# A change to a kernel

A Trainium2 kernel in raw Bass. Each change is traced through the code before it is run; then its result is given, and at the end why.

## The inputs

The reference program's inputs, by name, type and shape:

~~~text
x: float32 [8, 512, 256]
ctx_1024: float32 [8, 64, 256]
mask_BxS2_bf1: bool [8, 64]
mask_Bx1x1xS2_ff1: float32 [8, 1, 1, 64]
mask_SxS2_ik1: int32 [512, 64]
g_xattn: float32 [4]
g_ffn: float32 [4]
L0_xattn_Wq: float32 [256, 256]
L0_xattn_bq: float32 [256]
L0_xattn_Wkv: float32 [256, 512]
L0_xattn_bkv: float32 [512]
L0_xattn_Wo: float32 [256, 256]
L0_xattn_bo: float32 [256]
L0_ffn_gamma_light: float32 [256]
L0_ffn_wq_light: float32 [256, 512]
L0_ffn_wkv_light: float32 [256, 1024]
L0_ffn_wo_light: float32 [512, 256]
L0_ffn_q_routing_token: float32 [256]
L0_ffn_kv_routing_token: float32 [256]
L0_ffn_gamma_heavy: float32 [256]
L0_ffn_wq_heavy: float32 [256, 512]
L0_ffn_wkv_heavy: float32 [1024, 256]
L0_ffn_wo_heavy: float32 [512, 256]
L1_xattn_Wq: float32 [256, 256]
L1_xattn_bq: float32 [256]
L1_xattn_Wk: float32 [256, 256]
L1_xattn_bk: float32 [256]
L1_xattn_Wv: float32 [256, 256]
L1_xattn_bv: float32 [256]
L1_xattn_Wo: float32 [256, 256]
L1_xattn_bo: float32 [256]
L1_ffn_ln_gamma: float32 [256]
L1_ffn_ln_beta: float32 [256]
L1_ffn_fc1_q: int32 [256, 1024]
L1_ffn_fc1_scales: float32 [2, 1024]
L1_ffn_fc1_bias: float32 [1024]
L1_ffn_fc2_q: int32 [1024, 256]
L1_ffn_fc2_scales: float32 [8, 256]
L1_ffn_fc2_bias: float32 [256]
L2_xattn_Wq: float32 [256, 256]
L2_xattn_bq: float32 [256]
L2_xattn_Wk: float32 [256, 256]
L2_xattn_bk: float32 [256]
L2_xattn_Wv: float32 [256, 256]
L2_xattn_bv: float32 [256]
L2_ffn_wf: float32 [256, 256]
L2_ffn_uf: float32 [256, 256]
L2_ffn_bf: float32 [256]
L2_ffn_wi: float32 [256, 256]
L2_ffn_ui: float32 [256, 256]
L2_ffn_bi: float32 [256]
L2_ffn_wc: float32 [256, 256]
L2_ffn_uc: float32 [256, 256]
L2_ffn_bc: float32 [256]
L2_ffn_wo: float32 [256, 256]
L2_ffn_uo: float32 [256, 256]
L2_ffn_bo: float32 [256]
L2_ffn_in_c: float32 [256]
L3_xattn_w_q: float32 [256, 256]
L3_xattn_b_q: float32 [256]
L3_xattn_w_k: float32 [256, 256]
L3_xattn_b_k: float32 [256]
L3_xattn_w_v: float32 [256, 256]
L3_xattn_b_v: float32 [256]
L3_xattn_w_o: float32 [256, 256]
L3_xattn_b_o: float32 [256]
L3_ffn_gate_w: float32 [8, 256]
L3_ffn_rms_w: float32 [256]
L3_ffn_W1: float32 [8, 704, 256]
L3_ffn_W2: float32 [8, 704, 256]
L3_ffn_W3: float32 [8, 256, 704]
~~~

## The kernel

This version passes the check below. Parts that the changes do not touch are left out, as marked.

~~~python
from contextlib import ExitStack
from math import exp
import concourse.bass as bass
from concourse import mybir
import numpy as np
F32 = mybir.dt.float32
BF16 = mybir.dt.bfloat16
I32 = mybir.dt.int32
U8 = mybir.dt.uint8
ALU = mybir.AluOpType
ACT = mybir.ActivationFunctionType
AX_X = mybir.AxisListType.X
P = 128
B, S, D = 8, 512, 256
TB = S // P
NT = B * TB
KD = D // P
SC = 64
# ... lines 19 to 21 left out
G = 4
GR = P // G
# ... lines 24 to 26 left out
NE, DE = 8, 704
KE = -(-DE // P)
HE = DE // 2
# ... lines 30 to 65 left out
def constant_columns():
    at, cols = 0, {}
# ... lines 68 to 73 left out
CONST_AT, CONST_N = constant_columns()
W_N, A_N = 9216, 17100
def runs(numbers):
    out = []
    for n in sorted(numbers):
        if out and out[-1][1] == n:
            out[-1][1] = n + 1
        else:
            out.append([n, n + 1])
    return out
class Carver:
    def __init__(self, tensor, first, end):
        self.tensor, self.at, self.end = tensor, first, end
    def take(self, *shape):
        n = 1
        for s in shape:
            n *= s
        ap = self.tensor[:, self.at:self.at + n]
        self.at += n
        assert self.at <= self.end, (self.at, self.end)
        if len(shape) == 2:
            ap = ap.rearrange("p (a b) -> p a b", b=shape[1])
        elif len(shape) == 3:
            ap = ap.rearrange("p (a b c) -> p a b c", b=shape[1], c=shape[2])
        elif len(shape) == 4:
            ap = ap.rearrange("p (a b c d) -> p a b c d", b=shape[1], c=shape[2], d=shape[3])
        return ap
class Order:
    def __init__(self, eng, sem):
        self.eng, self.sem, self.base, self.k, self.i, self.per = eng, sem, 0, 0, None, 0
    def mark(self, ins):
        ins.then_inc(self.sem, 1)
        self.k += 1
    def turn(self, i, per):
        self.base, self.i, self.per, self.k = self.base + self.k, i, per, 0
    def end(self, turns):
        assert self.k == self.per, (self.k, self.per)
        self.base, self.i, self.k = self.base + turns * self.per, None, 0
    def settle(self, back=0):
        v = self.base + self.k - back
        self.eng.wait_ge(self.sem, v if self.i is None else self.i * self.per + v)
class Names:
    pass
def flamingo_kernel(nc, T, out, stages):
    ctx = ExitStack()
    with ctx:
# ... lines 120 to 123 left out
        numbers, handles, clears = [[], []], [[], []], []
        def stage_sems(k):
# ... lines 126 to 128 left out
            handles[k % 2] = held = [nc.alloc_semaphore(name=f"held{k}_{num}", num=num) for num in numbers[k % 2]]
            taken = []
            def take(name):
                if len(taken) < len(held):
                    num = held[len(taken)].num
                    nc.release_semaphore(held[len(taken)])
                    held[len(taken)] = nc.alloc_semaphore(name=name, num=num)
                else:
                    held.append(nc.alloc_semaphore(name=name))
                taken.append(held[len(taken)].num)
                numbers[k % 2] = taken
                return held[len(taken) - 1]
            return take
        x_all = sb("x_all", [P, NT + TB, D])
# ... lines 143 to 151 left out
        mean_var = sb("mean_var", [P, TB, 2])
        var_eps = sb("var_eps", [P, TB])
        rstd = sb("rstd", [P, TB])
        moe_small = sb("moe_small", [P, MOE_N])
        PS = ctx.enter_context(nc.psum_tensor("PS", [P, 8, 512], F32))
        def const(name, rows=P):
            at, n = CONST_AT[name]
# ... lines 159 to 167 left out
        x_updated = sem("x_updated")
        zeros_ready = sem("zeros_ready")
        sems_cleared = sem("sems_cleared")
# ... lines 171 to 175 left out
        plans = []
        for k, name in enumerate(stages):
            s = Names()
            s.name, s.k = name, k
            s.previous = plans[-1] if plans else None
            if plans:
                plans[-1].next = s
            half = STAGES.index(name) % 2
            s.w = Carver(mem, half * W_N, (half + 1) * W_N)
            s.a = Carver(mem, 2 * W_N, 2 * W_N + A_N)
            s.mem = mem
# ... lines 187 to 192 stand in the diff
            s.gate_out = tg[:, 7:8]
            s.gate = tg[:, STAGES.index(name) // 2 + 4 * (STAGES.index(name) % 2):][:, 0:1]
            stage, s.own_sem = stage_sems(k), sem
            s.var_ready, s.rstd_ready, s.ln_ready, s.xnT_psum, s.xnT_ready = (
                stage(f"{name}_{n}") for n in ("var_ready", "rstd_ready", "ln_ready", "xnT_psum", "xnT_ready"))
# ... lines 198 to 201 left out
            plans.append(s)
        block = ctx.enter_context(nc.Block())
        def dve_layernorm(dve, order, s, i, last_read=None):
            for t in range(TB):
                order.mark(dve.bn_stats(stats[:, t, :], x_all[:, i * TB + t, :]))
            order.settle()
            dve.sem_inc(spare, 1)
# ... lines 209 to 211 left out
            dve.tensor_scalar(var_eps[:], mean_var[:, :, 1], LN_EPS, None, ALU.add).then_inc(s.var_ready, 1)
            dve.wait_ge(s.rstd_ready, i + 1)
            dve.wait_ge(s.xnT_psum, KD * i)
            if last_read is not None:
                dve.wait_ge(*last_read)
            for t in range(TB):
                dve.tensor_scalar(xn[:, t, :], x_all[:, i * TB + t, :], mean_var[:, t, 0:1], rstd[:, t:t + 1],
                                  ALU.subtract, ALU.mult).then_inc(s.ln_ready, 1)
        def ln_stats(dve, order, i, t):
            order.mark(dve.bn_stats(stats[:, t, :], x_all[:, i * TB + t, :]))
        def ln_variance(dve, order, s):
            order.settle()
            dve.sem_inc(spare, 1)
            for t in range(TB):
                order.mark(dve.bn_aggr(mean_var[:, t, :], stats[:, t, :]))
            order.settle()
            dve.tensor_scalar(var_eps[:], mean_var[:, :, 1], LN_EPS, None, ALU.add).then_inc(s.var_ready, 1)
        def ln_apply(dve, s, i):
            dve.wait_ge(s.rstd_ready, i + 1)
            dve.wait_ge(s.xnT_psum, KD * i)
            for t in range(TB):
                dve.tensor_scalar(xn[:, t, :], x_all[:, i * TB + t, :], mean_var[:, t, 0:1], rstd[:, t:t + 1],
# ... lines 234 to 240 stand in the diff
            if s.k == 0:
                eng.wait_ge(ctx_ready, 2 * KD)
            if s.k > 0 and plans[s.k - 1].looks_ahead:
                eng.wait_ge(plans[s.k - 1].xnT_ready, KD * (B + 1))
        def pool_rstd(pool, s, i):
            pool.wait_ge(s.var_ready, i + 1)
            nc.gpsimd.tensor_tensor(rstd[:], var_eps[:], minus_half[:], ALU.pow).then_inc(s.rstd_ready, 1)
        def pe_transpose_xn(pe, s, i, banks=(0, 1), src=None, ready=None):
            src = xn if src is None else src
            for k in range(KD):
                for t in range(TB):
                    if k == 0:
                        pe.wait_ge(ready or s.ln_ready, TB * i + t + 1)
                    last = nc.tensor.transpose(PS[:, banks[k], t * P:(t + 1) * P], src[:, t, k * P:(k + 1) * P], ident)
                last.then_inc(s.xnT_psum, 1)
        def act_copy_xnT(act, s, i, banks=(0, 1)):
            for k in range(KD):
                act.wait_ge(s.xnT_psum, KD * i + k + 1)
                nc.scalar.activation(xnT[:, k, :], PS[:, banks[k], :], ACT.Copy).then_inc(s.xnT_ready, 1)
        env = Names()
        env.LN_MARKS, env.PS, env.act_copy_xnT, env.const = LN_MARKS, PS, act_copy_xnT, const
        env.ctx2T, env.dve_layernorm, env.ident, env.mean_var = ctx2T, dve_layernorm, ident, mean_var
        env.minus_half, env.nc, env.ones_bf = minus_half, nc, ones_bf
        env.pe_transpose_xn, env.pool_rstd, env.rstd, env.spare = pe_transpose_xn, pool_rstd, rstd, spare
        env.stage_start, env.stats, env.var_eps, env.x_all = stage_start, stats, var_eps, x_all
        env.x_updated, env.xn, env.xnT, env.zeros_ready = x_updated, xn, xnT, zeros_ready
        env.x_loaded = x_loaded
# ... lines 268 to 282 stand in the diff
                    load_x(sp, 0)
                    for dst, src in s.loads:
# ... lines 285 to 287 left out
                for later in plans[k + 1:k + 2]:
                    for dst, src in later.first_loads:
                        sp.dma_start(dst, src).then_inc(later.keys_loaded, 16)
                    for dst, src in later.loads:
                        sp.dma_start(dst, src).then_inc(later.weights_loaded, 16)
                    if later.early_sync_program:
# ... lines 294 to 299 stand in the diff
            pool.wait_ge(pool_order, 1)
            order = Order(pool, pool_order)
            order.k = 1
            for s in plans:
# ... lines 304 to 306 left out
        def _(act):
# ... lines 308 to 314 left out
            nc.scalar.activation(tg[:], tg[:], ACT.Tanh).then_inc(gates_ready, 1)
            for k in range(KD):
                act.wait_ge(ctx_psum, k + 1)
                src = PS[:, k, :].rearrange("p (b s) -> p b s", s=SC)
                for e in range(2):
                    nc.scalar.activation(ctx2T[:, k, :, e * SC:(e + 1) * SC], src, ACT.Copy).then_inc(ctx_ready, 1)
# ... lines 321 to 324 left out
        def _(dve):
# ... lines 326 to 329 left out
            dve.sem_inc(zeros_ready, 1)
# ... lines 331 to 348 left out
def plan_xattn(s, T, sem, small):
    L = s.name[:2]
    s.rope, s.masked = L == "L0", L in ("L0", "L1")
    take = s.w.take
# ... lines 353 to 376 left out
    s.vbd = take(B, D)
    s.max, s.maxT = take(S), take(S)
# ... lines 379 to 388 stand in the diff
        s.mask_row = take(B * SC // 2).bitcast(BF16)
# ... lines 390 to 396 stand in the diff
        "den_psum", "recip_ready", "o_ready", "y_psum", "biased")}
    s.front = plan_routing(s, T, sem, small) if L == "L3" else None
    s.turns = B + 4 if s.front else B + 2
    s.units = plan_units(s, T, sem, small) if L == "L0" else None
    if s.units:
        s.sync_program = units_sync
# ... lines 403 to 409 stand in the diff
def all_turns(eng, turn, order=None, marks=0):
    turn(0, 0, first=True)
    with eng.Fori(0, (B - 2) // 2) as j:
# ... lines 413 to 416 left out
    if order is not None:
        order.end((B - 2) // 2)
    turn(B - 1, 1, ahead=False)
    turn(B, 0, ahead=False, drain=True)
BANK_O, BANK_DEN, BANK_M = 4, 5, 6
def xattn_pe(pe, e, s):
    PS, nc = e.PS, e.nc
# ... lines 424 to 441 left out
    def turn_xn(b, k):
        for t in range(TB):
            if k == 0:
                pe.wait_ge(s.ln_ready, TB * b + t + 1)
            last = nc.tensor.transpose(PS[:, BANK_M + k, t * P:(t + 1) * P], e.xn[:, t, k * P:(k + 1) * P], e.ident)
        last.then_inc(s.xnT_psum, 1)
    def query(b, f):
        pe.wait_ge(s.xnT_ready, KD * (b + 1))
# ... lines 450 to 496 left out
    def values(b, f):
# ... lines 498 to 501 left out
        for c in range(G):
            at = (G * f + c) * GR
# ... lines 504 to 548 left out
        nc.tensor.matmul(out, e.const("before"), m.picked[:, TB * NE:(2 * TB + 1) * NE], start=True, stop=False)
# ... lines 550 to 559 left out
    for n in range(s.turns):
        now, before, old, route, place = turn_of(s, n)
# ... lines 562 to 595 left out
        def banks_free():
# ... lines 597 to 601 left out
            else:
                wait_for(pe, e.x_updated, s.x_before + TB * min(n - 2, B) if n > 2 else 0)
# ... lines 604 to 639 left out
    u.sum, u.minus_mean, u.ssq, u.rstd, u.n2 = (c.take(NT) for _ in range(5))
# ... lines 641 to 643 left out
    u.end = c.at + S
    u.sems = {n: sem(f"{s.name}_unit_{n}") for n in ("summed", "mean", "squared", "scaled", "ready", "product", "dot", "dots")}
    u.stored = [sem(f"{s.name}_unit_stored{h}") for h in range(2)]
    return u
def units_sync(sp, e, s):
    u = s.units
    for b in range(EARLY_UNITS):
        if b == 3:
            sp.wait_ge(s.xnT_psum, KD * B)
# ... lines 653 to 656 left out
def unit_rows(act, e, u, b):
    act.wait_ge(u.sems["scaled"], b + 1)
    for t in range(TB):
        n = b * TB + t
        e.nc.scalar.activation(u.unit[:, b % 2, t, :], e.x_all[:, n, :], ACT.Identity, bias=u.shift[:, n:n + 1],
                             scale=u.scale[:, n:n + 1]).then_inc(u.sems["ready"], 1)
def sum_of_products(act, e, u, b):
    for t in range(TB):
        act.wait_ge(u.sems["product"], b + 1)
        tile = u.unit[:, b % 2, t, :]
        e.nc.scalar.activation(tile, tile, ACT.Copy, accum_out=u.raw[:, b * TB + t:b * TB + t + 1]).then_inc(u.sems["dot"], 1)
def product(pool, e, u, b):
    pool.wait_ge(u.stored[b % 2], 16 * (b // 2 + 1))
    tiles = u.unit[:, b % 2, :, :]
    e.nc.gpsimd.tensor_tensor(tiles, tiles, u.token.rearrange("p (o d) -> p o d", o=1).broadcast_to([P, TB, D]), ALU.mult)\
        .then_inc(u.sems["product"], 1)
def dots(pool, e, u, b):
    c = slice(b * TB, (b + 1) * TB)
    pool.wait_ge(u.sems["dot"], TB * (b + 1))
# ... lines 676 to 681 stand in the diff
        nc.scalar.activation(s.kT[:, f, :], PS[:, f, :], ACT.Identity, bias=s.bk[:, f:f + 1]).then_inc(s.sems["k_ready"], 1)
    def copy_xnT(b, k):
        act.wait_ge(s.xnT_psum, KD * b + k + 1)
        wait_for(act, s.sems["q_psum"], KD * b)
        nc.scalar.activation(e.xnT[:, k, :], PS[:, BANK_M + k, :], ACT.Copy).then_inc(s.xnT_ready, 1)
# ... lines 687 to 697 left out
    def copy_max(b):
        act.wait_ge(s.sems["maxT_psum"], b + 1)
        nc.scalar.activation(s.maxT, PS[:, BANK_DEN if s.front else BANK_M, :], ACT.Copy).then_inc(s.sems["maxT_ready"], 1)
# ... lines 701 to 711 left out
    def copy_lr(b):
        act.wait_ge(m.sems["lr_psum"], b + 1)
        wait_for(act, m.sems["picked"], b - 1)
        nc.scalar.activation(m.logits[:, b % 2, :], PS[:, BANK_M, 0:TB * NE], ACT.Copy).then_inc(m.sems["lr_ready"], 1)
    def copy_ranks(b):
        act.wait_ge(m.sems["ranks_psum"], b + 1)
        wait_for(act, m.sems["slots"], b - 1)
        nc.scalar.activation(m.ranks[:, b % 2, :], PS[:, BANK_DEN, 0:(TB + 1) * NE], ACT.Copy).then_inc(m.sems["ranks_ready"], 1)
# ... lines 720 to 730 left out
    def residual(b):
# ... lines 732 to 736 left out
        act.dma_start(m.T["out"][b * S:(b + 1) * S, :].rearrange("(t p) d -> p t d", p=P),
                      e.x_all[:, b * TB:(b + 1) * TB, :]).then_inc(m.out_stored, 16)
    def apply_norm(b):
        act.wait_ge(m.sems["xn_shift"], b + 1)
        wait_for(act, s.xnT_psum, KD * b)
        for t in range(TB):
            nc.scalar.activation(e.xn[:, t, :], e.x_all[:, b * TB + t, :], ACT.Identity,
                                 bias=m.xn_shift[:, b * TB + t:b * TB + t + 1], scale=s.rstd[:, b * TB + t:b * TB + t + 1]).then_inc(s.ln_ready, 1)
    u = s.units
    def unit_sums(b):
        act.wait_ge(e.x_updated, s.x_before + TB * (b + 1))
        wait_for(act, u.sems["dot"], TB * (b - 1))
        for t in range(TB):
            n = b * TB + t
            nc.scalar.activation(u.unit[:, b % 2, t, :], e.x_all[:, n, :], ACT.Copy, accum_out=u.sum[:, n:n + 1])\
                .then_inc(u.sems["summed"], 1)
    def unit_squares(b):
        act.wait_ge(u.sems["mean"], b + 1)
        for t in range(TB):
            n = b * TB + t
            nc.scalar.activation(u.unit[:, b % 2, t, :], e.x_all[:, n, :], ACT.Square, bias=u.minus_mean[:, n:n + 1],
                                 accum_out=u.ssq[:, n:n + 1]).then_inc(u.sems["squared"], 1)
    if m:
        apply_norm(0)
    for k in range(KD):
        copy_xnT(0, k)
    act.wait_ge(s.weights_loaded, 16 * len(s.loads))
    for f in range(KD):
# ... lines 765 to 781 stand in the diff
            unit_rows(act, e, u, n - 4)
        if route:
# ... lines 784 to 797 left out
        if route:
            ratios(n - 3)
            copy_ranks(n - 3)
# ... lines 801 to 809 stand in the diff
        for t in range(TB):
            order.mark(dve.bn_aggr(s.mean_var[:, b * TB + t, :], e.stats[:, t, :]))
        order.settle()
        c = slice(b * TB, (b + 1) * TB)
        dve.tensor_scalar(s.var_eps[:, c], s.mean_var[:, c, 1], LN_EPS, None, ALU.add).then_inc(s.var_ready, 1)
    def apply(b):
        dve.wait_ge(s.rstd_ready, b + 1)
        wait_for(dve, s.xnT_psum, KD * b)
        for t in range(TB):
# ... lines 819 to 824 stand in the diff
        order.mark(dve.tensor_scalar(s.keep, s.mask_u8 if s.rope else s.mask, 0.0, None, ALU.not_equal))
        order.mark(dve.tensor_scalar(s.bias_of_key, s.mask_of_key_u8 if s.rope else s.mask_of_key, 0.0, None, ALU.not_equal))
        order.mark(dve.memset(s.ones_row, 1.0))
# ... lines 828 to 855 left out
    dve.sem_inc(s.sems["keys"], 1)
# ... lines 857 to 888 left out
    def add_out(b):
        dve.wait_ge(s.sems["biased"], b + 1)
        for t in range(TB):
            dve.wait_ge(s.sems["y_psum"], 2 * b + t // 2 + 1)
            tile = e.x_all[:, b * TB + t, :]
            dve.scalar_tensor_tensor(tile, PS[:, BANK_M + 1 - t // 2, (t % 2) * D:(t % 2 + 1) * D], s.gate, tile, ALU.mult, ALU.add)\
                .then_inc(e.x_updated, 1)
# ... lines 896 to 953 left out
    def norm_stats(b):
        dve.wait_ge(e.x_updated, s.x_before + TB * (b + 1))
# ... lines 956 to 958 left out
        for t in range(TB):
            order.mark(dve.bn_aggr(m.mean_var[:, t, :], m.stats[:, t, :]))
        order.settle()
        wait_for(dve, m.sems["norm_rstd"], b)
        order.mark(dve.tensor_scalar(m.var[:, 0, :], m.mean_var[:, :, 1], LN_EPS, None, ALU.add))
        order.settle()
        dve.scalar_tensor_tensor(m.var[:, 1, :], m.var[:, 0, :], 1e-6, m.mean_var[:, :, 1], ALU.mult, ALU.add)\
            .then_inc(m.sems["norm_var"], 1)
    def norm_scales(b):
# ... lines 968 to 970 left out
        dve.scalar_tensor_tensor(m.shift[:, par, :], m.mean_var[:, :, 0], -1.0, m.scale[:, par, :], ALU.mult, ALU.mult)\
            .then_inc(m.sems["norm_ready"], 1)
        dve.scalar_tensor_tensor(m.res_shift[:, par, :], m.mean_var[:, :, 0], m.minus_gate, m.rstd[:, par, 0, :], ALU.mult, ALU.mult)\
# ... lines 974 to 979 stand in the diff
        rotate(0)
    if not m:
        apply(1)
    dve.tensor_scalar(s.gbo, s.bo, s.gate, None, ALU.mult).then_inc(s.sems["setup"], 1)
    dve.wait_ge(s.sems["zeroed"], 2)
    for n in range(s.turns):
        now, before, old, route, place = turn_of(s, n)
        last = route and n >= B + 2
# ... lines 988 to 993 left out
            maxima(n, 0)
# ... lines 995 to 1013 stand in the diff
            normalise(n - 1, 0)
# ... lines 1015 to 1020 left out
def xattn_pool(pool, order, e, s):
    nc = e.nc
    m = s.front
    def xn_scales(b):
        c = slice(b * TB, (b + 1) * TB)
        pool.wait_ge(s.var_ready, b + 1)
        nc.gpsimd.tensor_tensor(s.rstd[:, c], s.var_eps[:, c], e.minus_half[:], ALU.pow).then_inc(s.rstd_ready, 1)
        if m:
            pool.wait_ge(s.rstd_ready, b + 1)
# ... lines 1030 to 1039 stand in the diff
        tiles = e.x_all[:, b * TB:(b + 1) * TB, :]
        nc.gpsimd.tensor_tensor(tiles, tiles, s.gbo.rearrange("p (o d) -> p o d", o=1).broadcast_to([P, TB, D]),
# ... lines 1042 to 1045 left out
    def norm_powers(b):
        pool.wait_ge(m.sems["norm_var"], b + 1)
        wait_for(pool, m.sems["residual"], TB * (b - 1))
        nc.gpsimd.tensor_tensor(m.rstd[:, b % 2, :, :].rearrange("p c t -> p (c t)"), m.var.rearrange("p c t -> p (c t)"),
                                m.minus_half, ALU.pow).then_inc(m.sems["norm_rstd"], 1)
    def row_ends(b):
# ... lines 1052 to 1059 left out
        pool.sem_inc(m.sems["meta_ready"], 1)
# ... lines 1061 to 1074 left out
    def unit_scales(b):
# ... lines 1076 to 1079 left out
        step(nc.gpsimd.tensor_tensor(u.n2[:, c], u.rstd[:, c], u.rstd[:, c], ALU.mult))
# ... lines 1081 to 1083 left out
        step(nc.gpsimd.tensor_tensor(u.scale[:, c], u.rstd[:, c], u.rnorm[:, c], ALU.mult))
# ... lines 1085 to 1092 left out
                nc.gpsimd.tensor_scalar(matrix[w][:, k, :], matrix[w][:, k, :], g, times, ALU.mult, ALU.mult)\
                    .then_inc(c.sems["setup"], 1)
# ... lines 1095 to 1101 stand in the diff
            if n + 1 < B:
                add_bias(n + 1)
# ... lines 1104 to 1114 left out
                dots(pool, e, u, n - 4)
        return
# ... lines 1117 to 1123 stand in the diff
        return
    order.mark(nc.gpsimd.memset(m.minus_half, -0.5))
    order.settle()
    add_bias(0)
    for n in range(s.turns):
# ... lines 1129 to 1135 stand in the diff
        if route:
            norm_powers(n - 3)
# ... lines 1138 to 1147 left out
    take = s.w.take
# ... lines 1149 to 1157 left out
    take = s.a.take
# ... lines 1159 to 1164 left out
    s.sems = {n: sem(f"{s.name}_{n}") for n in (
        "setup", "var2_ready", "rstd2_ready", "hn_ready", "up_psum", "y_ready", "down_psum", "residual")}
    s.looks_ahead = True
    s.pe, s.act, s.dve, s.pool = ffn1_pe, ffn1_act, ffn1_dve, ffn1_pool
def ffn1_pe(pe, e, s):
    PS, nc = e.PS, e.nc
# ... lines 1171 to 1174 left out
    with pe.Fori(0, B) as i:
        pe.wait_ge(s.xnT_ready, KD * (i + 1))
# ... lines 1177 to 1183 left out
        for t in range(TB):
            if t == TB - 1:
                front(i + 1)
            pe.wait_ge(e.x_updated, s.x_before + TB * i + max(t - 1, 0))
# ... lines 1188 to 1192 left out
def ffn1_act(act, order, e, s):
    PS, nc = e.PS, e.nc
    act.wait_ge(s.weights_loaded, 16 * len(s.loads))
    def front(i):
        for k in range(KD):
            act.wait_ge(s.xnT_psum, KD * i + k + 1)
            nc.scalar.activation(s.hT[:, k, :], PS[:, k, :], ACT.Identity, bias=s.beta[:, k:k + 1],
                                 scale=s.gamma[:, k:k + 1]).then_inc(s.xnT_ready, 1)
# ... lines 1201 to 1208 left out
def ffn1_dve(dve, order, e, s):
    PS = e.PS
# ... lines 1211 to 1216 left out
    def front(i):
        e.dve_layernorm(dve, order, s, i, last_read=(s.sems["residual"], 2 * i))
        dve.wait_ge(s.ln_ready, TB * (i + 1))
# ... lines 1220 to 1243 left out
def ffn1_pool(pool, order, e, s):
# ... lines 1245 to 1251 left out
    gate = s.gate.rearrange("p (o d) -> p o d", o=1).broadcast_to([P, TB, D])
    bias = s.gb2.rearrange("p (o d) -> p o d", o=1).broadcast_to([P, TB, D])
    with pool.Fori(0, B) as i:
        order.turn(i, 1)
        tiles = e.x_all[:, bass.ds(i * TB, TB), :]
# ... lines 1257 to 1265 left out
    take = s.w.take
# ... lines 1267 to 1274 left out
    take = s.a.take
# ... lines 1276 to 1284 left out
    s.sems = {n: sem(f"{s.name}_{n}") for n in (
        "k_psum", "k_ready", "qk_psum", "qk_ready", "v_psum", "v_ready", "setup", "scores", "shifted_ready",
        "exp_ready", "pT_psum", "pT_ready", "out_psum", "scaled")}
    s.pe, s.act, s.dve, s.pool = xattn2_pe, xattn2_act, xattn2_dve, xattn2_pool
def xattn2_pe(pe, e, s):
    PS, nc = e.PS, e.nc
# ... lines 1291 to 1339 left out
def xattn2_act(act, order, e, s):
    PS, nc = e.PS, e.nc
# ... lines 1342 to 1345 left out
    for f in range(KD + 1):
        act.wait_ge(s.sems["qk_psum"], f + 1)
        nc.scalar.activation(s.qk[:, f, :] if f < KD else s.qk_bias, PS[:, 2 + f, :], ACT.Copy).then_inc(s.sems["qk_ready"], 1)
# ... lines 1349 to 1362 left out
def xattn2_dve(dve, order, e, s):
    PS = e.PS
# ... lines 1365 to 1374 left out
    dve.sem_inc(s.sems["setup"], 1)
    e.dve_layernorm(dve, order, s, 0)
    def turn(i, par, first=False, ahead=True, drain=False):
# ... lines 1378 to 1395 left out
        if not first:
            dve.wait_ge(s.sems["exp_ready"], i)
            dve.wait_ge(e.x_updated, s.x_before + TB * (i - 1))
# ... lines 1399 to 1402 left out
            dve.sem_inc(s.sems["scaled"], 1)
            order.mark(dve.tensor_scalar(s.scale, s.scale, s.gate, None, ALU.mult))
            order.settle()
            for t in range(TB):
                dve.wait_ge(s.sems["out_psum"], 2 * (i - 1) + t // 2 + 1)
                tile = e.x_all[:, (i - 1) * TB + t, :]
                dve.scalar_tensor_tensor(tile, PS[:, 5 + t // 2, t % 2 * D:(t % 2 + 1) * D], s.scale[:, t:t + 1], tile,
                                         ALU.mult, ALU.add).then_inc(e.x_updated, 1)
# ... lines 1411 to 1418 left out
def plan_ffn2(s, T, sem, small):
    take = s.w.take
# ... lines 1421 to 1430 left out
                (s.uo, T["L2_ffn_uo"].rearrange("p (k n) -> p k n", k=KD)),
                (s.bo, T["L2_ffn_bo"].broadcast_to([P, D])), (s.c0, T["L2_ffn_in_c"])]
# ... lines 1433 to 1442 stand in the diff
    PS, nc = e.PS, e.nc
# ... lines 1444 to 1446 left out
    pe.wait_ge(s.sems["c_ready"], 1)
    with pe.Fori(0, B) as i:
        pe.wait_ge(s.xnT_ready, KD * (i + 1))
        for g in range(3):
            for m in range(KD):
                pe.wait_ge(s.sems["gate_ready"], NG * i)
# ... lines 1453 to 1455 left out
        for t in range(TB):
# ... lines 1457 to 1459 left out
            last.then_inc(s.sems["own_psum"], 1)
        pe.wait_ge(s.sems["c_ready"], i + 1)
        for g in range(3):
            for m in range(KD):
# ... lines 1464 to 1466 left out
                last.then_inc(s.sems["gate_psum"], 1)
        pe.wait_ge(s.sems["own_ready"], TB * (i + 1))
        e.pe_transpose_xn(pe, s, i + 1)
    pe.wait_ge(s.sems["c_ready"], B + 1)
# ... lines 1471 to 1474 left out
    last.then_inc(s.sems["last_psum"], 1)
def ffn2_act(act, order, e, s):
    PS, nc = e.PS, e.nc
# ... lines 1478 to 1480 left out
    with act.Fori(0, B) as i:
        act.wait_ge(s.sems["c_ready"], i + 1)
        for g in range(3):
            for m in range(KD):
                act.wait_ge(s.sems["gate_psum"], NG * i + KD * g + m + 1)
# ... lines 1486 to 1495 stand in the diff
    NG = 3 * KD
    dve.tensor_copy(s.cT, s.c0.rearrange("p (k o) -> p k o", o=1).broadcast_to([P, KD, S])).then_inc(s.sems["c_ready"], 1)
    e.dve_layernorm(dve, order, s, 0)
    with dve.Fori(0, B) as i:
        order.turn(i, e.LN_MARKS + 2)
        for t in range(TB):
            dve.wait_ge(s.sems["own_psum"], TB * i + 2 * (t // 2) + 2)
            dve.tensor_tensor(s.own[:, i * TB + t, :], PS[:, t // 2, (t % 2) * D:(t % 2 + 1) * D], s.bo, ALU.add)\
                .then_inc(s.sems["own_ready"], 1)
        e.dve_layernorm(dve, order, s, i + 1)
        dve.wait_ge(s.sems["gate_ready"], NG * i + 2 * KD)
        dve.wait_ge(s.sems["c_ready"], i + 1)
        dve.wait_ge(s.sems["gate_psum"], NG * (i + 1))
        order.mark(dve.tensor_tensor(s.cT, s.cT, s.gates[:, 0, :, :], ALU.mult))
        dve.wait_ge(s.sems["gate_ready"], NG * (i + 1))
        order.mark(dve.tensor_tensor(s.gates[:, 1, :, :], s.gates[:, 1, :, :], s.gates[:, 2, :, :], ALU.mult))
# ... lines 1512 to 1531 stand in the diff
        e.pool_rstd(pool, s, i + 1)
RE = B * S + P
# ... lines 1534 to 1536 left out
def plan_routing(s, T, sem, small):
# ... lines 1538 to 1541 left out
    h = Carver(small, 0, c.at)
    m.y_rows = [s.w.take(TB, ROW_N), s.w.take(TB, ROW_N), h.take(TB, ROW_N)]
    m.gate_w, m.rms_w = c.take(KD, NE), c.take(KD)
    m.stats, m.mean_var = c.take(TB, 6), c.take(TB, 2)
    m.var, m.rstd, m.minus_half, m.minus_gate = c.take(2, TB), c.take(2, 2, TB), c.take(2 * TB), c.take(1)
# ... lines 1547 to 1561 left out
    m.sems = {n: sem(f"{s.name}_{n}") for n in (
        "norm_var", "norm_rstd", "norm_ready", "y_ready", "residual", "yT_psum", "yT_ready", "lr_psum", "lr_ready",
        "xn_shift", "diff_ready", "ratio_ready", "share_ready", "picked", "ranks_psum", "ranks_ready", "slots", "meta_ready")}
# ... lines 1565 to 1575 left out
def plan_moe(s, T, sem, small):
# ... lines 1577 to 1595 left out
    s.sems = {n: sem(f"{s.name}_{n}") for n in (
        "tiles_ready", "rowT_psum", "rowT_ready", "up_psum", "gate_psum", "silu_ready", "meta_part", "meta_ready",
        "h_ready", "hT_psum", "hT_ready", "y_psum", "y_copied")}
    s.row_loaded_s = [sem(f"{s.name}_row_loaded{n}") for n in range(4)]
    s.expert_loaded_s = [s.own_sem(f"{s.name}_expert_loaded{n}") for n in range(2, NE)]
    s.experts_here, s.added_s = [s.own_sem(f"{s.name}_{n}") for n in ("experts_here", "added")]
# ... lines 1602 to 1638 left out
def moe_pe(pe, e, s):
    PS, nc = e.PS, e.nc
# ... lines 1641 to 1650 left out
    def widen(j):
# ... lines 1652 to 1657 left out
        for g in range(2):
            for half in range(2):
                for k in range(KD):
                    at = (g * KD + k) * DE + half * HE
                    last = nc.tensor.matmul(PS[:, 1 + 2 * g + half, 0:HE], m.rowT[:, j % 2, k, :], w[:, :, at:at + HE],
                                            start=k == 0, stop=k == KD - 1)
                last.then_inc(s.sems["gate_psum"] if g else s.sems["up_psum"], 1)
# ... lines 1665 to 1673 left out
    def narrow(j):
# ... lines 1675 to 1677 left out
        for n in range(KE):
            at = 2 * KD * DE + n * D
# ... lines 1680 to 1695 left out
    PS, nc = e.PS, e.nc
# ... lines 1697 to 1713 left out
        wait_for(act, s.sems["gate_psum"], 2 * (j - 1))
# ... lines 1715 to 1742 left out
def moe_dve(dve, order, e, s):
    PS = e.PS
# ... lines 1745 to 1757 left out
    def table(a, b):
        shape = [P, b - a, NE]
        starts, tiles, tmp = e.const("slot_start")[:, a:b], m.wide[:, a:b, :], s.tile_tmp[:, a:b]
# ... lines 1761 to 1783 left out
            dve.wait_ge(s.sems["gate_psum"], 2 * j + half + 1)
# ... lines 1785 to 1830 left out
    take = s.w.take
# ... lines 1832 to 1843 left out
    take = s.a.take
# ... lines 1845 to 1851 left out
    s.a.at = s.a.end - TB * S
    s.earlier = s.a.take(TB, S)
# ... lines 1854 to 1861 left out
    s.mean_var, s.per_k = c.take(TB, 2), c.take(1)
# ... lines 1863 to 1868 left out
    s.sems = {n: sem(f"{s.name}_{n}") for n in (
        "setup", "sumsq_ready", "rnorm_ready", "unit_ready", "dots_ready", "cd_psum",
        "shifted", "cd_exp", "cd_final", "cd_log", "cd_u", "score_row", "score_psum", "score_ready", "score_stored",
        "scores_spread", "slots_ready",
        "forth_loaded0", "forth_loaded1", "zero_rows", "results_stored", "light_x", "merged")}
# ... lines 1874 to 1882 left out
        p.heavy, p.sems = heavy, {n: sem(f"{s.name}_{part}_{n}") for n in names}
# ... lines 1884 to 1889 left out
RANK_STEP = SCORE_STEP + 1
RANKS_PER_STEP = 3
# ... lines 1892 to 1957 left out
    PS, nc = e.PS, e.nc
# ... lines 1959 to 2153 left out
    PS, nc = e.PS, e.nc
# ... lines 2155 to 2258 left out
def colt_dve(dve, order, e, s):
    PS = e.PS
# ... lines 2261 to 2373 left out
    for j in range(LIGHT_STEPS):
        routing = j < LIGHT_STEPS // 2 and j % 2 == 1
        ranks = []
        if j >= RANK_STEP:
            at = (j - RANK_STEP) * RANKS_PER_STEP
# ... lines 2379 to 2449 left out
def colt_pool(pool, order, e, s):
# ... lines 2451 to 2460 left out
    def scatter(n):
# ... lines 2462 to 2465 left out
        at = (B - 1 - i) * TB + t
# ... lines 2467 to 2482 left out
    for i in range(B):
        pool.wait_ge(s.sems["results_stored"], 16 * (i + 1))
        wait_for(pool, s.sems["merged"], TB * i)
        for t in range(TB):
            at = (B - 1 - i) * TB + t
# ... lines 2488 to 2496 left out
def lay_out(i):
# ... lines 2498 to 2500 left out
    for name, a in shape_constants().items():
# ... lines 2502 to 2504 left out
        at, n = CONST_AT[name]
# ... lines 2506 to 2508 left out
    for L in ("L0", "L1"):
        t[f"mask_of_key_{L}"] = np.tile(t[f"mask_{L}"].reshape(B, SC).T, (2, 1))
    wkv, bkv = i["L0_xattn_Wkv"], i["L0_xattn_bkv"]
    xa = {"L0": (i["L0_xattn_Wq"], wkv[:, :D], wkv[:, D:], i["L0_xattn_Wo"], i["L0_xattn_bq"], bkv[:D], bkv[D:], i["L0_xattn_bo"])}
    for L, q in (("L1", "W{} b{}"), ("L3", "w_{} b_{}")):
        wn, bn = q.split()
        xa[L] = tuple(i[f"{L}_xattn_{wn.format(c)}"].T for c in "qkvo") + tuple(i[f"{L}_xattn_{bn.format(c)}"] for c in "qkvo")
    for L, (wq, wk, wv, wo, bq, bk, bv, bo) in xa.items():
# ... lines 2517 to 2571 left out
~~~

## The check

Each version is built for the chip and then run in the instruction-level simulator with its race detector on. The run must end, and the outputs must be finite and agree with the reference within bounds. A version can fail by a data race, a semaphore race, a deadlock, NaN or inf, wrong values, a read of memory that it has not written, or a refusal by the build. The simulator fills memory that was never written with NaN and refuses most reads of bytes that still belong to an earlier tile.

## Change 1, to the kernel above

~~~diff
--- before.py
+++ after.py
@@ -187,6 +187,7 @@
             s.x_before = NT * k
             s.weights_loaded = loaded[k]
             s.looks_ahead = s.stores = False
+            s.handed = None
             s.early_sync_program = s.sync_program = None
             s.first_loads, s.loads = [], []
             s.keys_loaded = sem(f"{name}_keys_loaded") if name.endswith("xattn") and name != "L2_xattn" else None
@@ -234,7 +235,8 @@
                                   ALU.subtract, ALU.mult).then_inc(s.ln_ready, 1)
         LN_MARKS = 2 * TB
         def stage_start(eng, s):
-            eng.wait_ge(x_updated, s.x_before)
+            if not s.handed:
+                eng.wait_ge(x_updated, s.x_before)
             if s.k >= 2:
                 eng.wait_ge(sems_cleared, s.k - 1)
                 eng.sem_inc(spare, 1)
@@ -268,15 +270,17 @@
         env.pool_order, env.ln_stats, env.ln_variance, env.ln_apply = pool_order, ln_stats, ln_variance, ln_apply
         def load_x(sp, b):
             sp.dma_start(x_all[:, b * TB:(b + 1) * TB, :], T["x"][b].rearrange("(t p) d -> p t d", p=P)).then_inc(x_loaded[min(b, 2)], 16)
+        def clear_sems(sp, k):
+            for lo, hi in runs(clears[k]):
+                last = sp.sem_clear(range(lo, hi))
+            last.then_inc(sems_cleared, 1)
         @block.sync
         def _(sp):
             for k, s in enumerate(plans):
                 if k > 0:
                     sp.wait_ge(x_updated, NT * k)
-                if k >= 2:
-                    for lo, hi in runs(clears[k]):
-                        last = sp.sem_clear(range(lo, hi))
-                    last.then_inc(sems_cleared, 1)
+                if k >= 2 and not s.handed:
+                    clear_sems(sp, k)
                 if k == 0:
                     for dst, src in s.first_loads:
                         sp.dma_start(dst, src).then_inc(s.keys_loaded, 16)
@@ -294,6 +298,11 @@
                         later.early_sync_program(sp, env, later)
                 if s.sync_program:
                     s.sync_program(sp, env, s)
+                for later in plans[k + 1:k + 2]:
+                    if later.handed:
+                        for entered in (s.xnT_psum, s.xnT_ready, s.ln_ready, s.rstd_ready):
+                            sp.wait_ge(entered, 1)
+                        clear_sems(sp, k + 1)
         @block.gpsimd
         def _(pool):
             nc.gpsimd.memset(minus_half[:], -0.5).then_inc(pool_order, 1)
@@ -379,10 +388,11 @@
     take = s.a.take
     s.kbd = take(B, KD, P)
     s.qT = take(3, KD, S)
+    s.gbo = take(D)
+    s.mean_var, s.var_eps, s.rstd = take(NT, 2), take(NT), take(NT)
     s.probsT = take(KD, 4, S)
     s.o = take(2, KD, S)
     s.recip = take(S)
-    s.gbo = take(D)
     if s.masked:
         s.keep = take(B * SC)
         s.bias_of_key = take(B)
@@ -390,7 +400,8 @@
         s.ones_row = take(P // 2).bitcast(BF16)
     if s.rope:
         s.raw, s.rot2 = take(KD, S), take(KD, S)
-    s.mean_var, s.var_eps, s.rstd = take(NT, 2), take(NT), take(NT)
+    s.handed = s.previous if L == "L3" else None
+    s.stats_in_turn = {0: (2,), 1: (3, 4), 2: (5, 6), 3: (7,)} if s.handed else {0: (2, 3, 4), 1: (5, 6), 2: (7,)}
     s.sems = {n: sem(f"{s.name}_{n}") for n in (
         "k_psum", "k_ready", "v_psum", "v_ready", "keys", "zeroed", "setup", "q_psum", "q_ready", "swap_psum", "swap_read", "q_roped",
         "scores", "max_ready", "maxT_psum", "maxT_ready", "shifted_psum", "exp_ready", "pv_psum",
@@ -403,7 +414,6 @@
     s.pe, s.act, s.dve, s.pool = xattn_pe, xattn_act, xattn_dve, xattn_pool
 def turn_of(s, n):
     return n < B, 0 <= n - 1 < B, 0 <= n - 2 < B, s.front and 0 <= n - 3 < B, s.front and 0 <= n - 4 < B
-STATS_IN_TURN = {0: (2, 3, 4), 1: (5, 6), 2: (7,)}
 def wait_for(eng, sem, value):
     if not (isinstance(value, int) and value <= 0):
         eng.wait_ge(sem, value)
@@ -676,6 +686,11 @@
     e.nc.gpsimd.tensor_tensor(u.dots[:, c], u.raw[:, c], u.norm[:, c], ALU.mult).then_inc(u.sems["dots"], 1)
 def xattn_act(act, order, e, s):
     PS, nc = e.PS, e.nc
+    handed = s.handed
+    if handed:
+        tail_last(act, e, handed)
+        for b in range(SUMS_ON_DVE):
+            tail_tanh(act, e, handed, b)
     act.wait_ge(s.keys_loaded, 16 * len(s.first_loads))
     for f in range(KD):
         act.wait_ge(s.sems["k_psum"], f + 1)
@@ -765,17 +780,25 @@
         query(0, f)
     if m:
         apply_norm(1)
+    if handed:
+        for b in range(SUMS_ON_DVE, 4):
+            tail_tanh(act, e, handed, b)
     act.wait_ge(s.sems["keys"], 1)
     for n in range(s.turns):
         now, before, old, route, place = turn_of(s, n)
         if n + 1 < B:
             for k in range(KD):
                 copy_xnT(n + 1, k)
+        if handed and n == 1:
+            act.wait_ge(e.x_updated, s.x_before)
         if before:
             exponentials(n - 1, 0)
         if n + 1 < B:
             for f in range(KD):
                 query(n + 1, f)
+        if handed and n == 0:
+            for b in range(4, B):
+                tail_tanh(act, e, handed, b)
         if u and 0 <= n - 3 < EARLY_UNITS:
             unit_sums(n - 3)
         if u and 0 <= n - 4:
@@ -801,9 +824,12 @@
             residual(n - 3)
 def xattn_dve(dve, order, e, s):
     PS = e.PS
+    handed = s.handed
     def stats(b):
         if s.k == 0:
             dve.wait_ge(e.x_loaded[min(b, 2)], 16 * (B - 2) if b >= 2 else 16)
+        if handed:
+            dve.wait_ge(e.x_updated, s.x_before - NT + TB * (b + 1))
         for t in range(TB):
             order.mark(dve.bn_stats(e.stats[:, t, :], e.x_all[:, b * TB + t, :]))
         order.settle()
@@ -819,6 +845,10 @@
             n = b * TB + t
             dve.tensor_scalar(e.xn[:, t, :], e.x_all[:, n, :], s.mean_var[:, n, 0:1], s.rstd[:, n:n + 1],
                               ALU.subtract, ALU.mult).then_inc(s.ln_ready, 1)
+    if handed:
+        for b in range(SUMS_ON_DVE):
+            tail_sum(dve, e, handed, b)
+        tail_add(dve, e, handed, 0)
     stats(0)
     dve.wait_ge(s.keys_loaded, 16 * len(s.first_loads))
     if s.masked:
@@ -974,6 +1004,8 @@
             .then_inc(m.sems["norm_ready"], 1)
         dve.tensor_scalar(m.res_scale[:, par, :], m.rstd[:, par, 0, :], s.gate_out, 1.0, ALU.mult, ALU.add)\
             .then_inc(m.sems["norm_ready"], 1)
+    if handed:
+        tail_add(dve, e, handed, 1)
     stats(1)
     dve.wait_ge(s.weights_loaded, 16 * len(s.loads))
     if s.rope:
@@ -995,19 +1027,24 @@
         if n == 0:
             place_values(0)
             place_values(1)
+        if handed and n == 0:
+            tail_add(dve, e, handed, 2)
         if route and not last:
             norm_stats(n - 3)
         if old:
             normalise(n - 2, 1)
         if route:
             norm_scales(n - 3)
-        for b in STATS_IN_TURN.get(n, ()):
+        for b in s.stats_in_turn.get(n, ()):
             stats(b)
         if now:
             maxima(n, 1)
         if n == 0:
             place_values(2)
             place_values(3)
+        if handed and n == 0:
+            for b in range(3, B):
+                tail_add(dve, e, handed, b)
         if s.rope and n + 1 < B:
             rotate(n + 1)
         if before:
@@ -1030,10 +1067,21 @@
             order.mark(nc.gpsimd.tensor_tensor(m.xn_shift[:, c], s.mean_var[:, c, 0], s.rstd[:, c], ALU.mult))
             order.settle()
             nc.gpsimd.tensor_scalar(m.xn_shift[:, c], m.xn_shift[:, c], -1.0, None, ALU.mult).then_inc(m.sems["xn_shift"], 1)
-    xn_scales(0)
+    handed = s.handed
+    if not handed:
+        xn_scales(0)
     nc.gpsimd.memset(s.max, 0.0).then_inc(s.sems["zeroed"], 1)
     nc.gpsimd.memset(s.vbd, 0.0).then_inc(s.sems["zeroed"], 1)
+    if handed:
+        tail_sum_on_pool(pool, e, handed, 2)
+        tail_sum_on_pool(pool, e, handed, 3)
+        xn_scales(0)
+        tail_sum_on_pool(pool, e, handed, 4)
+        tail_sum_on_pool(pool, e, handed, 5)
     xn_scales(1)
+    if handed:
+        tail_sum_on_pool(pool, e, handed, 6)
+        tail_sum_on_pool(pool, e, handed, 7)
     pool.wait_ge(s.sems["setup"], 1)
     def add_bias(b):
         pool.wait_ge(s.ln_ready, TB * (b + 1))
@@ -1095,7 +1143,7 @@
     if u:
         add_bias(0)
         for n in range(B + 2):
-            for b in STATS_IN_TURN.get(n, ()):
+            for b in s.stats_in_turn.get(n, ()):
                 xn_scales(b)
             if n < 2:
                 fold_gamma(n)
@@ -1117,7 +1165,7 @@
     if not m:
         add_bias(0)
         for n in range(B):
-            for b in STATS_IN_TURN.get(n, ()):
+            for b in s.stats_in_turn.get(n, ()):
                 xn_scales(b)
             if n + 1 < B:
                 add_bias(n + 1)
@@ -1129,7 +1177,7 @@
         now, before, old, route, place = turn_of(s, n)
         if place:
             row_ends(n - 4)
-        for b in STATS_IN_TURN.get(n, ()):
+        for b in s.stats_in_turn.get(n, ()):
             xn_scales(b)
         if n + 1 < B:
             add_bias(n + 1)
@@ -1433,10 +1481,11 @@
     take = s.a.take
     s.cT = take(KD, S)
     s.gates = take(3, KD, S)
+    s.a.at = s.a.end - (NT + TB) * D
     s.own = take(NT, D)
     s.last = take(TB, D)
     s.sems = {n: sem(f"{s.name}_{n}") for n in (
-        "added", "gate_psum", "gate_ready", "c_ready", "own_psum", "own_ready", "last_psum", "sum_ready", "tanh_ready")}
+        "gate_psum", "gate_ready", "c_ready", "own_psum", "own_ready", "last_psum", "last_ready", "sum_ready", "pool_sum", "tanh_ready")}
     s.looks_ahead = True
     s.pe, s.act, s.dve, s.pool = ffn2_pe, ffn2_act, ffn2_dve, ffn2_pool
 def ffn2_pe(pe, e, s):
@@ -1486,10 +1535,31 @@
                 nc.scalar.activation(s.gates[:, g, m, :], PS[:, 2 + KD * g + m, :], ACT.Tanh if g == 2 else ACT.Sigmoid,
                                      bias=s.bg[:, g, m:m + 1]).then_inc(s.sems["gate_ready"], 1)
         e.act_copy_xnT(act, s, i + 1)
-    with act.Fori(0, B) as i:
-        act.wait_ge(s.sems["sum_ready"], i + 1)
-        own = s.own[:, bass.ds(i * TB, TB), :]
-        nc.scalar.activation(own, own, ACT.Tanh).then_inc(s.sems["tanh_ready"], 1)
+SUMS_ON_DVE = 2
+def tail_last(act, e, f):
+    act.wait_ge(f.sems["last_psum"], 1)
+    e.nc.scalar.activation(f.last, e.PS[:, 2:4, :].rearrange("p b (t d) -> p (b t) d", d=D), ACT.Copy).then_inc(f.sems["last_ready"], 1)
+def tail_tanh(act, e, f, b):
+    if b < SUMS_ON_DVE:
+        act.wait_ge(f.sems["sum_ready"], b + 1)
+    else:
+        act.wait_ge(f.sems["pool_sum"], b - SUMS_ON_DVE + 1)
+    own = f.own[:, b * TB:(b + 1) * TB, :]
+    e.nc.scalar.activation(own, own, ACT.Tanh).then_inc(f.sems["tanh_ready"], 1)
+def tail_sum(dve, e, f, b):
+    dve.wait_ge(f.sems["own_ready"], NT)
+    dve.wait_ge(f.sems["last_psum"], 1)
+    own = f.own[:, b * TB:(b + 1) * TB, :]
+    dve.tensor_tensor(own, e.PS[:, 2:4, :].rearrange("p b (t d) -> p (b t) d", d=D), own, ALU.add).then_inc(f.sems["sum_ready"], 1)
+def tail_sum_on_pool(pool, e, f, b):
+    pool.wait_ge(f.sems["own_ready"], NT)
+    pool.wait_ge(f.sems["last_ready"], 1)
+    own = f.own[:, b * TB:(b + 1) * TB, :]
+    e.nc.gpsimd.tensor_tensor(own, own, f.last, ALU.add).then_inc(f.sems["pool_sum"], 1)
+def tail_add(dve, e, f, b):
+    dve.wait_ge(f.sems["tanh_ready"], b + 1)
+    tiles = e.x_all[:, b * TB:(b + 1) * TB, :]
+    dve.scalar_tensor_tensor(tiles, f.own[:, b * TB:(b + 1) * TB, :], f.gate, tiles, ALU.mult, ALU.add).then_inc(e.x_updated, TB)
 def ffn2_dve(dve, order, e, s):
     PS = e.PS
     dve.wait_ge(s.weights_loaded, 16 * len(s.loads))
@@ -1512,20 +1582,6 @@
         order.settle()
         dve.tensor_tensor(s.cT, s.cT, s.gates[:, 1, :, :], ALU.add).then_inc(s.sems["c_ready"], 1)
     order.end(B)
-    dve.wait_ge(s.sems["own_ready"], NT)
-    dve.wait_ge(s.sems["last_psum"], 1)
-    order.mark(dve.tensor_copy(s.last, PS[:, 2:4, :].rearrange("p b (t d) -> p (b t) d", d=D)))
-    order.settle()
-    with dve.Fori(0, B) as i:
-        own = s.own[:, bass.ds(i * TB, TB), :]
-        dve.tensor_tensor(own, own, s.last, ALU.add).then_inc(s.sems["sum_ready"], 1)
-    with dve.Fori(0, B) as i:
-        dve.wait_ge(s.sems["tanh_ready"], i + 1)
-        tiles = e.x_all[:, bass.ds(i * TB, TB), :]
-        dve.scalar_tensor_tensor(tiles, s.own[:, bass.ds(i * TB, TB), :], s.gate, tiles, ALU.mult, ALU.add)\
-            .then_inc(s.sems["added"], 1)
-    dve.wait_ge(s.sems["added"], B)
-    dve.sem_inc(e.x_updated, NT)
 def ffn2_pool(pool, order, e, s):
     e.pool_rstd(pool, s, 0)
     with pool.Fori(0, B) as i:
~~~

### Trace

1. Inventory, in diff order.
- Setup: `s.handed = None`. `stage_start` skips the `x_updated` wait if handed.
- `clear_sems` becomes a function. For a handed stage it runs at the end of the sync program's previous stage, after `xnT_psum`, `xnT_ready`, `ln_ready` and `rstd_ready` of that stage reach 1.
- `plan_xattn`: `gbo`, `mean_var`, `var_eps`, `rstd` move ahead of `probsT`. `handed` is set for L3. `stats_in_turn` for a handed stage is 0:(2), 1:(3,4), 2:(5,6), 3:(7).
- ACT, DVE and Pool of xattn: L3 runs the ffn2 tail (last copy, sums, tanh, adds into `x_all`).
- The three Pool turn loops use the new table.
- ffn2: `own` and `last` move to the end of the A area. Semaphore `added` goes; `last_ready` and `pool_sum` come. The old tail loops are removed.

2. Memory. `own` plus `last` take (32+4)·256 = 9216, so they start at 17100−9216 = 7884; `cT` and `gates` fill 0..4096. In L3, `kbd` is 0..2048, `qT` to 5120, `gbo` to 5376, the statistics to 5504, `probsT` to 9600, `o` to 11648, `recip` to 12160. Can `kbd` or `qT` overwrite `cT` while PE reads it? ACT begins with `act.wait_ge(f.sems["last_psum"], 1)` and DVE with the same wait in `tail_sum`, after PE's last product. `gbo` and the statistics touch neither `cT`, `gates` nor `own`.

3. `probsT` and `o` overlap `own`. ACT at n=1 runs `act.wait_ge(e.x_updated, s.x_before)` before `exponentials(0, 0)`, and the DVE adds reach that value in turn 0: x_before−32 + 8·4 = x_before. The normalised output depends on the exponentials. That overlap is closed for the printed writers.

4. PSUM banks 2 and 3 hold the last product. DVE reads them for b=0,1, ACT once. ACT issues `tail_last` and the tanh for b=0,1 (waiting `sum_ready` 1 and 2) before the first `k_ready`. Whether PE waits for `k_ready` before writing banks 2 and 3 is in left-out lines. Open.

5. Early clear. L3 reuses numbers of the stage two before it. The sync engine waits until one instruction of each of PE, ACT, DVE and Pool in ffn2 has incremented; each of these follows that engine's older waits in its stream. `sems_cleared` still counts up in stage order. The semaphores of ffn2 used by the tail belong to the other parity and are cleared only after `x_updated` reaches the end of L3. No fault appears in the printed lines.

6. `then_inc(e.x_updated, TB)` adds 4 from a compute instruction. The Trainium skill's key constraints say compute semaphores step by 1, DMA by 16. Whether a step of 4 is refused is not decidable from the print. A moderate risk.

7. Start-up order of the tail.
- DVE: sums 0 and 1, add 0 (tanh ≥ 1), `stats(0)`.
- Pool: `tail_sum_on_pool` 2 and 3 need `last_ready` from ACT's first instruction; then `xn_scales(0)` needs `var_ready` 1.
- ACT: last, tanh 0 and 1, keys, `apply_norm(0)` needs `xn_shift` 1.
- DVE later: add 1, `stats(1)`. Pool: sums 4, 5, `xn_scales(1)`, sums 6, 7, then `setup`. ACT: `apply_norm(1)`, tanh 2 and 3 (`pool_sum` 1, 2).

Each printed wait is fed by something earlier.

8. Turn 0. DVE `tail_add(2)` needs tanh 3, done before ACT's turn loop. `stats(2)` then gives `var_ready` 3, for which Pool turn 0 waits. DVE adds 3..7 need tanh 8; ACT issues tanh 4..7 after `query(1, f)`, with `pool_sum` up to 6 already possible, since Pool has issued all six sums before its loop. ACT's turn-1 wait comes after those. No cycle among these.

9. The new table has turn 3, and L3 has `route` true from n=3 (`s.front and 0 <= n - 3 < B`). Is the Pool order in that turn consistent with DVE's? Pool, turn n=3, in order:
- `if place:` is false (n−4 = −1);
- `for b in s.stats_in_turn.get(n, ()): xn_scales(b)` gives `xn_scales(7)`, whose first line is `pool.wait_ge(s.var_ready, b + 1)`, so `var_ready` ≥ 8;
- `add_bias(4)`;
- `if route: norm_powers(n-3)`, so `norm_powers(0)`, the only printed increment of `norm_rstd`.

10. DVE, turn n=3, in order:
- `if route and not last: norm_stats(n - 3)`, with `last` false (n < 10). `norm_stats(0)` skips its `norm_rstd` wait because the value is 0, and increments `norm_var`;
- `normalise(1, 1)`;
- `if route: norm_scales(n - 3)`, so `norm_scales(0)`;
- only then `stats(7)`, the eighth increment of `var_ready`.

11. Does `norm_scales(0)` really depend on `norm_powers(0)`? Its first three lines are left out, but the printed ones read `m.rstd[:, par, 0, :]` for `res_shift` and `res_scale`. `norm_powers(b)` writes exactly `m.rstd[:, b % 2, :, :]` and signals `norm_rstd`. A correct base needs a wait for `norm_rstd` ≥ b+1 between them. DVE's earlier wait in `norm_stats` covers only value b, so for b=0 nothing else on DVE supplies it.

12. Is there another source for `var_ready` 8? Stats 0 and 1 come before the loop, 2 in turn 0, 3 and 4 in turn 1, 5 and 6 in turn 2: seven increments. The eighth is only `stats(7)` in turn 3. DVE stands at `norm_rstd` ≥ 1, with `stats(7)` behind it. Pool stands at `var_ready` ≥ 8, with `norm_powers(0)` behind it. Both streams issue in order, so neither moves.

13. Why did the base not meet this? Its table ended at turn 2, `{0: (2, 3, 4), 1: (5, 6), 2: (7,)}`, and `route` starts at 3, so `xn_scales` and `norm_powers` never fell in one turn. In turns 1 and 2 of the new table `route` is false and no such pair forms.

14. Remaining place: `clear_sems` with an empty list would leave `last` unset, but only if L3 were stage 1. In a full run it is later.

15. Weighing. The open points (PSUM banks 2 and 3, the step of 4) are possible only through unseen lines or rules. The cycle in turn 3 holds on every schedule, given the wait that the `m.rstd` reads require. The forecast is that L3 stops in turn 3 with DVE and Pool waiting on each other.

Verdict before the run: it deadlocks (chance of passing: 4 in 100).

### Result

The version failed with a data race.

~~~text
PsumBankConflict: PSUM bank conflict (core 0): Activation READ(PS) and the earlier DVE READ(PS) both use PSUM bank 2, partitions 0-31, and nothing orders them: the earlier instruction is DVE instruction #1841 and engine Activation is only synchronized with DVE instructions through #1840.
Prior Instruction I-9286 : DVE TensorTensor wait:S[L2_ffn_last_psum]>=1 out=[dt.float32@mem_set+26316:[[35532, 128], [1, 1024]]] in=[dt.float32@PS_set+1024:[[4096, 128], [1, 1024]], dt.float32@mem_set+26316:[[35532, 128], [1, 1024]]] op=AluOpType.add  update:S[L2_ffn_sum_ready]++1
Current Instruction I-3677 : ACT Activation wait:S[L2_ffn_last_psum]>=1 out=[dt.float32@mem_set+34508:[[35532, 128], [1, 1024]]] in=[dt.float32@PS_set+1024:[[4096, 128], [1, 1024]], 0, 1, 0] func=ActivationFunctionType.Copy  update:S[L2_ffn_last_ready]++1
~~~

## Trying a fix

The message names two reads of PSUM bank 2: ACT's `tail_last` copy, and DVE's `tail_sum` as instruction #1841. ACT is ordered only through DVE's #1840. Both wait for `last_psum` 1 and take `PS[:, 2:4, :]`; the change's new `tail_last` runs beside DVE's sums. Two reads of one bank and quadrant collide too.

One engine must read the product. ACT already copies it to `f.last` for Pool, so DVE can wait for `last_ready` and add that copy. PE must not refill these banks early: `stage_start` lost its `x_updated` wait, and left-out lines of `xattn_pe` likely write them, so PE takes the same wait.

Steps 9 to 12 also hold: `stats(7)` leaves turn 3 for turn 2, the nearest place.

~~~diff
--- before.py
+++ after.py
@@ -402,5 +402,5 @@
         s.raw, s.rot2 = take(KD, S), take(KD, S)
     s.handed = s.previous if L == "L3" else None
-    s.stats_in_turn = {0: (2,), 1: (3, 4), 2: (5, 6), 3: (7,)} if s.handed else {0: (2, 3, 4), 1: (5, 6), 2: (7,)}
+    s.stats_in_turn = {0: (2,), 1: (3, 4), 2: (5, 6, 7)} if s.handed else {0: (2, 3, 4), 1: (5, 6), 2: (7,)}
     s.sems = {n: sem(f"{s.name}_{n}") for n in (
         "k_psum", "k_ready", "v_psum", "v_ready", "keys", "zeroed", "setup", "q_psum", "q_ready", "swap_psum", "swap_read", "q_roped",
@@ -431,4 +431,6 @@
 BANK_O, BANK_DEN, BANK_M = 4, 5, 6
 def xattn_pe(pe, e, s):
+    if s.handed:
+        pe.wait_ge(s.handed.sems["last_ready"], 1)
     PS, nc = e.PS, e.nc
     pe.wait_ge(s.keys_loaded, 16 * len(s.first_loads))
@@ -1549,7 +1551,7 @@
 def tail_sum(dve, e, f, b):
     dve.wait_ge(f.sems["own_ready"], NT)
-    dve.wait_ge(f.sems["last_psum"], 1)
+    dve.wait_ge(f.sems["last_ready"], 1)
     own = f.own[:, b * TB:(b + 1) * TB, :]
-    dve.tensor_tensor(own, e.PS[:, 2:4, :].rearrange("p b (t d) -> p (b t) d", d=D), own, ALU.add).then_inc(f.sems["sum_ready"], 1)
+    dve.tensor_tensor(own, own, f.last, ALU.add).then_inc(f.sems["sum_ready"], 1)
 def tail_sum_on_pool(pool, e, f, b):
     pool.wait_ge(f.sems["own_ready"], NT)
~~~

Only ACT now reads the product in PSUM; DVE and Pool share the SBUF copy after `last_ready`. ACT's copy needs only `last_psum`, which PE signals before its new wait, so no cycle arises. `var_ready` reaches 8 in turn 2, before `norm_powers(0)` is needed. No space total changes. The remaining risk lies in left-out routing and key lines, which may touch the area of `own` or count on the old entry wait. Chance of passing: 72 in 100.

The patched version passed the check.

The run confirms that the three hunks together pass the check; the patched version was not run on a chip. The patch cures the fault, since DVE's sums in the tail no longer read these banks. It gives up DVE's sums straight from PSUM, which now wait for ACT's copy. That one engine must read the product was too strict: letting `tail_last` wait for `sum_ready` at `SUMS_ON_DVE` would also order the reads. The PE wait guesses at left-out lines; neither it nor the table hunk was tested alone.

## Why change 1 failed

The Trainium skill's PSUM page decides the case: two engines on one bank and quadrant must be ordered, reads against reads included.

In the kernel before the change, DVE alone read the last product from these banks, in `order.mark(dve.tensor_copy(s.last, ...))`, and made all the sums from `s.last`.

A chip would be harmed when the reads overlap, which one shared release makes likely: that page measured ScalarE-read with VectorE-read raising `PSUM_COLLISION` and mostly returning wrong data.

The trace in hindsight. Step 4 went wrong. It wrote "DVE reads them for b=0,1, ACT once" and then asked only whether PE overwrites banks 2 and 3. It took two readers as harmless without checking. Step 15 then called the open points possible only through unseen lines or rules, and ranked a turn-3 stop first although the tail reads come before any turn.

The cycle of steps 9 to 12 is likely real, given the left-out wait in `norm_scales` that step 11 infers. No run shows it, since the failing run stopped earlier and the patched version takes `stats(7)` and `xn_scales(7)` in turn 2.

Step 6's doubt about `then_inc(e.x_updated, TB)` is answered for the check: the patched version keeps that line and passed. The Trainium skill's overview says compute semaphores step by 1, so the chip stays unsettled.

To carry over. When a change gives a second engine a read of a PSUM bank, look for an order between the two reads themselves, by one wait or a chain of waits; a common wait on the PE producer does not order them, and unordered reads of one bank and quadrant by two engines can collide.
